# A change to a kernel

A Trainium2 kernel in raw Bass. Each change is traced through the code before it is run; then its result is given, and at the end why.

## The inputs

From the reference program:

~~~python
kernel_name = 'mk_adj_preln_d1_adj_128_b05fe6'
_drawn_inputs = setup_inputs
def setup_inputs(seed: int = 0):
    np.random.seed(seed)
    _w = jnp.asarray
    def _rec_inputs():
        import jax
        import jax.numpy as jnp
        _gk = jax.random.key(seed)
        x = -0.000929 + 1 * jax.random.normal(jax.random.fold_in(_gk, 1), (8192, 128), jnp.float32)
        _a = jax.random.bernoulli(jax.random.fold_in(_gk, 2), 0.000488281, (8192, 8192))
        _a = jnp.logical_or(_a, jnp.swapaxes(_a, -1, -2))
        _a = jnp.logical_or(_a, jnp.eye(8192, dtype=bool))
        adj = _a.astype(jnp.int32)
        return x, adj
    x, adj = _rec_inputs()
    def _L0_gnn_setup():
        import jax, jax.numpy as jnp
        import numpy as np
        N = 8192
        IN_F = 128
        OUT_F = 128
        ALPHA = 0.2
        NEG_INF = -9000000000000000.0
        key = jax.random.key(seed)
        k1, k2, k3, k4 = jax.random.split(key, 4)
        h = jax.random.normal(k1, (N, IN_F), dtype=jnp.float32)
        adj = jax.random.randint(k2, (N, N), 0, 2, dtype=jnp.int32)
        W = jax.random.normal(k3, (IN_F, OUT_F), dtype=jnp.float32) * (1.0 / np.sqrt(IN_F))
        limit = 1.414 * np.sqrt(6.0 / (2 * OUT_F + 1))
        a = jax.random.uniform(k4, (2 * OUT_F, 1), dtype=jnp.float32, minval=-limit, maxval=limit)
        return {'h': h, 'adj': adj, 'W': W, 'a': a}
    _L0_gnn_all = _L0_gnn_setup()
    _L0_gnn_in = {k: v for k, v in _L0_gnn_all.items() if k in ('W', 'a', )}
    del _L0_gnn_all
    return {
        "x": x,
        "adj": adj,
        "L0_gnn_W": _L0_gnn_in["W"],
        "L0_gnn_a": _L0_gnn_in["a"],
    }
def setup_inputs(seed=0):
    import zlib
    import numpy as np
    out = dict(_drawn_inputs(seed))
    spreads = {}
    factors = {}
    for name, (base, spread) in spreads.items():
        noise = np.random.default_rng([zlib.crc32(name.encode()), seed]).standard_normal(out[name].shape)
        drawn = base * np.exp(spread * noise) if base else spread * noise
        out[name] = jnp.asarray(drawn.astype(out[name].dtype))
    for name, factor in factors.items():
        out[name] = (out[name] * factor).astype(out[name].dtype)
    return out
~~~

## The kernel

This version passes the check below. Parts that the changes do not touch are left out, as marked.

~~~python
from contextlib import ExitStack
import concourse.bass as bass
from concourse import mybir
ALU = mybir.AluOpType
ACT = mybir.ActivationFunctionType
AX_X = mybir.AxisListType.X
F32 = mybir.dt.float32
BF16 = mybir.dt.bfloat16
I32 = mybir.dt.int32
U8 = mybir.dt.uint8
P = 128
SLOPE = 0.2
# ... lines 13 to 16 left out
QUAD = 4
SQ = 32
RUN = 256
WORDS = RUN // QUAD
WB = WORDS // SQ
CHUNK = 4 * RUN
STEPS = CHUNK // P
BAND = CHUNK
TILES = BAND // P
UNIT = BAND // 2
BLOCKS = UNIT // SQ
RAW_SLOTS = 4
GATE_SLOTS = 2
WT_SLOTS = 4
GROUP = QUAD
BANK_TILES = 3
def graph_attention(nc, x, adj, w, a, out):
    N, F = x.shape
    NT = N // P
    BANDS = N // BAND
    CHUNKS = N // CHUNK
    UNITS = 2 * CHUNKS
    GROUPS = NT // GROUP
    FD = F + 1
    FE = F + 2
    PAIR = 2 * STEPS
    PAIRS = CHUNKS // 2
    BAND_STEPS = NT
# ... lines 45 to 51 stand in the diff
    r_rows = nc.dram_tensor("r_rows", (NT, P), F32).ap()
    with ExitStack() as ctx:
        def sb(name, shape, dt=F32):
            return ctx.enter_context(nc.sbuf_tensor(name, shape, dt))
        def sem(name):
            return ctx.enter_context(nc.semaphore(name))
        raw = sb("raw", [P, RAW_SLOTS, BLOCKS, RUN], I32)
        gate = sb("gate", [P, GATE_SLOTS, BLOCKS, RUN], U8)
        big = sb("big", [P, N])
        xs = sb("xs", [P, NT, F])
        wh = sb("wh", [P, NT, FE])
        weights = sb("weights", [P, WT_SLOTS, BAND])
        obuf = sb("obuf", [P, BAND])
        turned = big[:, 0:2 * WB * BAND].bitcast(I32).rearrange("p (s w i) -> p s w i", s=2, w=WB)
        turned_bytes = big[:, 0:2 * WB * BAND].bitcast(U8).rearrange("p (s w i b) -> p s w i b", s=2, w=WB, b=QUAD)
        rbc = big[:, 4 * BAND:6 * BAND].rearrange("p (h i) -> p h i", h=2)
# ... lines 68 to 73 stand in the diff
        ones = sb("ones", [P, P])
        tiny = sb("tiny", [P, P], BF16)
        mean_rows = sb("mean_rows", [P, BANK_TILES, FE], BF16)
        piece = sb("piece", [P, 3, F], BF16)
        rest = sb("rest", [P, 2, F])
# ... lines 79 to 84 stand in the diff
        shift = sb("shift", [P, NT])
        total = sb("total", [P, STEPS])
        dif = sb("dif", [P, STEPS])
# ... lines 88 to 110 left out
        ps = ctx.enter_context(nc.psum_tensor("ps", [P, 8, 512], F32))
        acc = [ps[:, 3 * k:3 * k + 3, 0:BANK_TILES * FE].rearrange("p b (t f) -> p b t f", f=FE) for k in range(2)]
        zps = [ps[:, 1:3, :], ps[:, 5:7, :]]
# ... lines 114 to 116 left out
        def last_acc(t, columns):
            at = (t - LAST_GROUPS[last_bank[t] - 3][0]) * FE
            return ps[:, last_bank[t], at:at + columns]
        def xt_bank(g):
            return 0 if g < 2 * EARLY and g % 2 else 7
        def product_banks(g):
            return ps[:, 3 + 2 * (g % 2):5 + 2 * (g % 2), 0:2 * FE]
# ... lines 124 to 135 stand in the diff
        late_ready, seed_ready = sem("late_ready"), sem("seed_ready")
        norm_ready, xn_act, xn_pool = sem("norm_ready"), sem("xn_act"), sem("xn_pool")
        xt_ready, ht_ready = sem("xt_ready"), sem("ht_ready")
# ... lines 139 to 145 stand in the diff
        rden_ready, sums_taken = sem("rden_ready"), sem("sums_taken")
        den_ready, filled, exp_ready = sem("den_ready"), sem("filled"), sem("exp_ready")
        elu_chain, out_ready = sem("elu_chain"), sem("out_ready")
        last_done, last_rden_ready, last_relu = sem("last_done"), sem("last_rden_ready"), sem("last_relu")
        last_exp, last_chain, last_ready = sem("last_exp"), sem("last_chain"), sem("last_ready")
        g_diag, g_spread = sem("g_diag"), sem("g_spread")
        g_adj, g_adj_free = sem("g_adj"), sem("g_adj_free")
        g_scores, g_probs, g_sums = sem("g_scores"), sem("g_probs"), sem("g_sums")
        g_turned, g_copied, g_used = sem("g_turned"), sem("g_copied"), sem("g_used")
        g_rden, g_neg, g_exp, g_out = sem("g_rden"), sem("g_neg"), sem("g_exp"), sem("g_out")
        g_hacc_free = sem("g_hacc_free")
        g_stored = [sem(f"g_stored{k}") for k in range(2)]
# ... lines 158 to 167 left out
        adj_runs = adj.rearrange("(k q w x b) j -> w x b k q j", q=4, w=WB, x=SQ, b=QUAD)
        adj_tiles = adj.rearrange("(k a w y b) j -> a w b y k j", a=4, w=WB, y=SQ, b=QUAD)
        def load_x(eng, k, group):
            part = slice(group * SQ, (group + 1) * SQ)
            eng.dma_start(xs[part, k * STEPS:(k + 1) * STEPS, :].rearrange("p (w b) f -> p w (b f)", b=QUAD),
                          x_runs[group, k]).then_inc(x_in[k], 16)
        def load_unit(eng, band, unit, groups):
            chunk, half = unit // 2, unit % 2
            slot = unit % RAW_SLOTS
            for group in groups:
                first = chunk * CHUNK + group * RUN
# ... lines 179 to 184 stand in the diff
                rows = out_runs[group][:, bass.ds(band, 1), :, :].rearrange("y k w c -> y (k w) c")
                eng.dma_start(rows, obuf[part, :].rearrange("p (w c) -> p w c", w=WB)).then_inc(signal, 16)
        def store_last(eng, h, groups):
            eng.wait_ge(last_ready, len(LAST_GROUPS) if h else 2)
            for group in groups:
                part = slice(group * SQ, (group + 1) * SQ)
                eng.dma_start(out_runs[group][:, BANDS - 1, h, :], obuf[part, h * UNIT:(h + 1) * UNIT]).then_inc(out_done, 16)
        def safe(eng):
            eng.wait_ge(flag_ready, 1)
            return eng.value_load(flag[0:1, 0:1], min_val=0, max_val=1) == 1
        block = ctx.enter_context(nc.Block())
        @block.sync
        def _(sp):
# ... lines 198 to 212 stand in the diff
            def safe_path():
                def band_of_loads(band, half, rows=True):
                    for u in range(UNITS):
                        sp.wait_ge(gate_ready, band * UNITS + (u - RAW_SLOTS + 1))
                        load_unit(sp, band, u, (0, 1))
                        if u == UNITS - 4 and rows:
                            sp.wait_ge(r_stored, 16)
                            sp.wait_ge(weights_ready, band * BAND_STEPS + 1)
                            sp.dma_start(rbc[:, 1 - half, :], r_runs[bass.ds(band + 1, 1), :].to_broadcast([P, BAND]))\
                                .then_inc(r_in, 16)
                        if u == UNITS - 1:
                            sp.wait_ge(out_ready, band)
                            store_band(sp, band - 1, range(4), out_done)
                for u in range(RAW_SLOTS, UNITS):
                    sp.wait_ge(gate_ready, u - RAW_SLOTS + 1)
                    load_unit(sp, 0, u, (0, 1))
                    if u in ROWS_BEHIND:
                        load_rows(ROWS_BEHIND[u], (0, 1))
                band_of_loads(1, 1)
                with sp.Fori(1, BANDS // 2 - 1) as pair:
# ... lines 233 to 235 left out
                band_of_loads(BANDS - 1, 1, rows=False)
                store_last(sp, 0, range(4))
                store_last(sp, 1, (0, 1))
                sp.wait_ge(out_done, (BANDS - 1) * 64 + 128)
# ... lines 240 to 246 stand in the diff
                        sp.wait_ge(g_adj_free, k * TILES + (t + 1))
                        for group in range(4):
                            sp.dma_start(adj_rows[group * SQ:(group + 1) * SQ, :],
                                         adj_tiles[group, t // QUAD, t % QUAD][:, bass.ds(k, 1), :]
                                         .rearrange("y k j -> y (k j)")).then_inc(g_adj, 16)
            with sp.If(safe(sp)):
                safe_path()
                sp.nop()
            with sp.Else():
# ... lines 256 to 259 left out
        def _(pool):
            links = [0]
            def link(ins):
                links[0] += 1
                ins.then_inc(pool_chain, 1)
                pool.wait_ge(pool_chain, links[0])
            link(nc.gpsimd.memset(identf[:, :], 0.0))
            nc.gpsimd.affine_select(out=identf[:, :], in_=identf[:, :], compare_op=ALU.not_equal, fill=1.0,
                                    base=0, pattern=[[-1, P]], channel_multiplier=1).then_inc(consts, 1)
            nc.gpsimd.memset(ones[:, :], 1.0).then_inc(consts, 1)
            nc.gpsimd.memset(tiny[:, :], TINY).then_inc(consts, 1)
            nc.gpsimd.memset(mean_rows[:, :, :], 0.0).then_inc(consts, 1)
            def normalise(n, odd):
                row = [P, GROUP, F]
                t = slice((2 * n + odd) * GROUP, (2 * n + odd + 1) * GROUP)
                to = xn[n % 2][:, odd * GROUP:(odd + 1) * GROUP, :]
                link(nc.gpsimd.tensor_tensor(to, xs[:, t, :], mean[:, t].unsqueeze(2).to_broadcast(row), ALU.subtract))
                nc.gpsimd.tensor_tensor(to, to, scale[:, t].unsqueeze(2).to_broadcast(row), ALU.mult).then_inc(xn_pool, 1)
# ... lines 278 to 282 left out
            def late_variances(n):
                pool.wait_ge(stats_done, 2 * n + 2)
                part = slice(n * STEPS, (n + 1) * STEPS)
# ... lines 286 to 293 left out
                pool.wait_ge(seed_ready, n - EARLY + 1)
# ... lines 295 to 302 left out
                pool.sem_inc(norm_ready, 1)
# ... lines 304 to 311 left out
            def general_path():
                LINKS = 3
                pool.sem_inc(g_hacc_free, 2)
                def finish_tile(k, t):
# ... lines 316 to 325 left out
                    pool.sem_inc(g_hacc_free, 1)
# ... lines 327 to 335 left out
                    for group in range(4):
                        part = slice(group * SQ, (group + 1) * SQ)
                        rows = out_runs[group][:, bass.ds(k, 1), t // QUAD, (t % QUAD) * F:(t % QUAD + 1) * F]
# ... lines 339 to 349 left out
            with pool.Else():
                general_path()
                pool.nop()
# ... lines 353 to 362 stand in the diff
                    if n >= 2:
                        act.wait_ge(xt_ready, 2 * n - 2)
                for u in range(GROUP):
                    t = (2 * n + odd) * GROUP + u
                    ins = nc.scalar.activation(xn[n % 2][:, odd * GROUP + u, :], xs[:, t, :], ACT.Identity,
                                               bias=shift[:, t:t + 1], scale=scale[:, t:t + 1])
                ins.then_inc(xn_act, 1)
            def relu(g):
                act.wait_ge(xt_ready, g + 1)
                if g >= 2:
                    act.wait_ge(wh_done, g - 1)
                nc.scalar.activation(ht[:, g % 2, :], ps[:, xt_bank(g), :], ACT.Relu, scale=NORM,
                                     accum_out=hsum[:, g:g + 1]).then_inc(ht_ready, 1)
            def pairs(columns):
                return columns.rearrange("p (b t) -> p b t", b=2)
            def source_factors(g):
                act.wait_ge(wh_done, g + 1)
                act.wait_ge(bias_ready, 1)
                tiles = slice(g * GROUP, (g + 1) * GROUP)
                s2 = product_banks(g)[:, :, F::FE]
                nc.scalar.activation(pairs(wh[:, tiles, F]), s2, ACT.Exp, bias=bias[:, 0:1], scale=SLOPE)
                nc.scalar.activation(pairs(beta[:, tiles]), s2, ACT.Exp, bias=bias[:, 1:2], scale=1.0 - SLOPE)\
                    .then_inc(d_ready, 1)
            def deviations(n):
                act.wait_ge(var_ready, n + 1)
# ... lines 388 to 407 stand in the diff
                        .then_inc(gate_ready, 1)
                def load_next(band, u):
                    act.wait_ge(gate_ready, band * UNITS + (u + 1))
                    ahead = u + RAW_SLOTS
                    load_unit(act, band + ahead // UNITS, ahead % UNITS, (2, 3))
                def exp_rows(band):
                    act.wait_ge(z_turned, band + 1)
                    nc.scalar.activation(rbc[:, band, :].rearrange("p (b i) -> p b i", b=2), zps[band], ACT.Exp,
                                         scale=SLOPE - 1.0).then_inc(r_ready, 1)
                def store_rows():
                    act.wait_ge(z_turned, 3)
                    nc.scalar.activation(rt[0:NT, :], ps[0:NT, 6, 0:P], ACT.Exp, scale=SLOPE - 1.0).then_inc(rt_ready, 1)
                    act.wait_ge(rt_ready, 1)
                    act.dma_start(r_rows, rt[0:NT, :]).then_inc(r_stored, 16)
                def take_sums(band, half):
# ... lines 423 to 425 left out
                    for t in range(TILES):
                        rows, columns = slice(t * F, (t + 1) * F), acc[half][:, t // BANK_TILES, t % BANK_TILES, 0:F]
                        by = rden[:, half, t // BANK_TILES, t % BANK_TILES:t % BANK_TILES + 1]
                        ins = nc.scalar.activation(hbuf[:, rows], columns, ACT.Copy, scale=by)
                    ins.then_inc(sums_taken, 1)
# ... lines 431 to 442 stand in the diff
                        act.wait_ge(gate_ready, ahead - RAW_SLOTS + 1)
                    load_unit(act, ahead // UNITS, ahead % UNITS, (2, 3))
                    load_rows(ahead)
                def load_rows(u):
                    if u in ROWS_BEHIND:
                        for group in (2, 3):
                            load_x(act, ROWS_BEHIND[u], group)
# ... lines 450 to 473 stand in the diff
                            normalise(3, 1)
                        if u == 4:
                            relu(6)
                        if u == 5:
                            exp_rows(1)
                            relu(7)
                            normalise(4, 0)
                            normalise(4, 1)
# ... lines 482 to 516 left out
                for g, tiles in enumerate(LAST_GROUPS):
# ... lines 518 to 522 left out
                    for t in tiles:
                        ins = nc.scalar.activation(ebuf[:, t * F:(t + 1) * F], last_acc(t, F), ACT.Exp,
                                                   scale=last_rden[:, t:t + 1])
# ... lines 526 to 532 stand in the diff
                    if n > EARLY:
                        normalise(n, 0)
                        normalise(n, 1)
                    relu(2 * n)
                    relu(2 * n + 1)
                def tile_of_rows(tile, half):
                    act.wait_ge(g_scores, tile + 1)
                    act.wait_ge(g_hacc_free, tile + 1)
                    nc.scalar.activation(scores, scores, ACT.Exp, bias=nmax[:, 0:1],
# ... lines 542 to 545 left out
                    nc.scalar.activation(g_n, g_n, ACT.Exp).then_inc(g_exp, 1)
                act.sem_inc(g_sums, 2)
# ... lines 548 to 558 left out
        def _(dve):
            links = [0]
            def link(ins):
                links[0] += 1
                ins.then_inc(dve_chain, 1)
                dve.wait_ge(dve_chain, links[0])
            def statistics(n, part):
                dve.wait_ge(x_in[n], 64)
                for u in range(part * GROUP, (part + 1) * GROUP):
                    t = n * STEPS + u
                    ins = nc.vector.bn_stats(stats[:, t, :], xs[:, t, :])
                ins.then_inc(stats_done, 1)
            def variances(n):
                dve.wait_ge(stats_done, 2 * n + 2)
                part = slice(n * STEPS, (n + 1) * STEPS)
# ... lines 574 to 578 left out
                link(nc.vector.scalar_tensor_tensor(dif[:, :], dif[:, :], F / 4, dif[:, :], ALU.mult, ALU.mult))
                nc.vector.scalar_tensor_tensor(var[:, :], var[:, :], F * LN_EPS, dif[:, :], ALU.add, ALU.add)\
                    .then_inc(var_ready, 1)
            def deviations(n):
                part = slice(n * STEPS, (n + 1) * STEPS)
                dve.wait_ge(std_ready, n + 1)
                link(nc.vector.reciprocal(scale[:, part], scale[:, part]))
                link(nc.vector.scalar_tensor_tensor(shift[:, part], total[:, :], -0.5, scale[:, part], ALU.mult, ALU.mult))
                dve.sem_inc(norm_ready, 1)
            def seeds(n):
# ... lines 589 to 608 stand in the diff
            nc.vector.tensor_scalar(bias[:, 1:2], bound[:, 0:1], SLOPE - 1.0, None, ALU.mult).then_inc(bias_ready, 1)
# ... lines 610 to 615 stand in the diff
            def safe_path():
                def take_products(g):
                    dve.wait_ge(d_ready, g + 1)
                    tiles = slice(g * GROUP, (g + 1) * GROUP)
                    source = product_banks(g).rearrange("p b (t f) -> p b t f", f=FE)
                    to = wh[:, tiles, :].rearrange("p (b t) f -> p b t f", b=2)
                    nc.vector.tensor_tensor(to[:, :, :, 0:F], source[:, :, :, 0:F],
                                            to[:, :, :, F:FD].to_broadcast([P, 2, 2, F]), ALU.mult)
                    nc.vector.tensor_copy(to[:, :, :, FD], source[:, :, :, FD]).then_inc(wh_ready, 1)
# ... lines 625 to 629 left out
                def z_of_tiles(first, count, groups):
                    dve.wait_ge(wh_ready, groups)
                    part = slice(first, first + count)
# ... lines 633 to 639 left out
                def mean_in_pieces():
# ... lines 641 to 647 left out
                    link(nc.vector.tensor_scalar(piece[:, 0, :], piece[:, 0, :], identf[:, 0:1], None, ALU.mult))
                    link(nc.vector.scalar_tensor_tensor(piece[:, 1, :], piece[:, 1, :], identf[:, 1:2], piece[:, 0, :],
                                                        ALU.mult, ALU.add))
                    link(nc.vector.scalar_tensor_tensor(piece[:, 2, :], piece[:, 2, :], identf[:, 2:3], piece[:, 1, :],
                                                        ALU.mult, ALU.add))
                    nc.vector.tensor_copy(mean_rows[:, :, 0:F],
                                          piece[:, 2, :].unsqueeze(1).to_broadcast([P, BANK_TILES, F]))
                    nc.vector.tensor_copy(mean_rows[:, :, F], identf[:, 0:1].to_broadcast([P, BANK_TILES]))\
                        .then_inc(mean_rows_ready, 1)
# ... lines 657 to 667 stand in the diff
                    nc.vector.scalar_tensor_tensor(
                        weights[:, v % WT_SLOTS, 0:UNIT], rbc[:, 0, 0:UNIT], beta[:, v:v + 1],
                        turned_bytes[:, 0, v // QUAD, 0:UNIT, v % QUAD], ALU.max, ALU.mult).then_inc(half_ready, 1)
                def weigh_other_half(v):
                    dve.wait_ge(weights_used, v + 1)
                    nc.vector.scalar_tensor_tensor(
                        weights[:, v % WT_SLOTS, UNIT:BAND], rbc[:, 0, UNIT:BAND], beta[:, v:v + 1],
                        turned_bytes[:, 0, v // QUAD, UNIT:BAND, v % QUAD], ALU.max, ALU.mult).then_inc(weights_ready, 1)
# ... lines 676 to 681 left out
                def steps(band, half, pair, first=False, last=False):
                    for u in range(PAIR):
                        chunk, v = u // STEPS, u % STEPS
                        if v == 0:
                            dve.wait_ge(turned_ready, band * UNITS + pair * 4 + (2 * chunk + 2))
                        weigh(band, half, pair * PAIR + u, v, chunk)
                        if v in (3, 6) and not (last and chunk == 1):
                            ahead = 2 * chunk + 1 + v // 3
                            dve.wait_ge(gate_ready, band * UNITS + pair * 4 + (ahead + 1))
# ... lines 691 to 707 left out
                def fill_empty(band):
# ... lines 709 to 711 left out
                    for t in range(TILES):
                        rows = slice(t * F, (t + 1) * F)
                        ins = nc.vector.scalar_tensor_tensor(
# ... lines 715 to 731 left out
                def turn_ahead(u):
                    dve.wait_ge(gate_ready, u + 1)
                    turn_unit(u % GATE_SLOTS, u // 2 % 2, u % 2).then_inc(turned_ready, 1)
                def first_chunk():
                    dve.wait_ge(r_ready, 1)
                    dve.wait_ge(turned_ready, 1)
# ... lines 738 to 751 stand in the diff
                        if v == 3:
                            z_of_tiles(TILES, TILES, 4)
                        if v in (4, 6):
                            statistics(4, v // 2 - 2)
# ... lines 756 to 758 left out
                def first_band():
                    first_chunk()
                    for c in range(1, CHUNKS):
                        for v in range(STEPS):
                            if v == 0:
                                dve.wait_ge(turned_ready, 2 * c + 2)
# ... lines 765 to 775 stand in the diff
                            if (c, v) == (CHUNKS - 2, 2):
                                sum_of_rows()
                            if (c, v) == (CHUNKS - 2, 7):
                                z_of_tiles(2 * TILES, NT - 2 * TILES, GROUPS)
                            if (c, v) == (CHUNKS - 1, 2):
# ... lines 781 to 794 left out
                def last_band(band):
                    def columns_of(g):
                        return slice(LAST_GROUPS[g][0] * F, (LAST_GROUPS[g][-1] + 1) * F)
                    def divide(g):
                        tiles = LAST_GROUPS[g]
                        dve.wait_ge(last_done, g + 1)
                        nc.vector.reciprocal(last_rden[:, tiles[0]:tiles[-1] + 1],
                                             ps[:, last_bank[tiles[0]], F:len(tiles) * FE:FE]).then_inc(last_rden_ready, 1)
                    def add_rows(g):
                        tiles, c = LAST_GROUPS[g], columns_of(g)
                        dve.wait_ge(last_relu, g + 1)
                        rows = xs[:, band * TILES + tiles[0]:band * TILES + tiles[-1] + 1, :]
# ... lines 807 to 825 left out
                    divide(4)
                    finish(2)
                    add_rows(3)
# ... lines 829 to 842 stand in the diff
                for band in range(2, BANDS - 2):
                    band_of_weights(band, band % 2)
                band_of_weights(BANDS - 2, 0)
                band_of_weights(BANDS - 1, 1, last=True)
                last_band(BANDS - 1)
            def general_path():
                links[0] = common
                def take_products(g):
                    dve.wait_ge(wh_done, g + 1)
                    tiles = slice(g * GROUP, (g + 1) * GROUP)
                    nc.vector.tensor_copy(wh[:, tiles, :].rearrange("p (b t) f -> p b (t f)", b=2), product_banks(g))\
                        .then_inc(wh_ready, 1)
# ... lines 855 to 862 left out
                dve.wait_ge(wh_ready, GROUPS)
                row = [P, GROUP, P]
                eye = identf[:, :].unsqueeze(1).to_broadcast(row)
                dve.sem_inc(g_adj_free, 1)
                for k in range(2, RAW_SLOTS):
                    dve.wait_ge(raw_in[k], 64)
# ... lines 869 to 881 left out
                def tile_of_rows(tile, half):
# ... lines 883 to 889 left out
                    for t in range(NT):
                        columns = scores[:, t * P:(t + 1) * P].rearrange("p (a y) -> p a y", a=4)
                        k, v, b = t // TILES, t % TILES // QUAD, t % QUAD
                        ins = nc.vector.scalar_tensor_tensor(columns, adj_columns[:, k, v, b], 0.0, columns,
# ... lines 894 to 897 left out
                    for t in range(NT):
                        columns = scores[:, t * P:(t + 1) * P].rearrange("p (a y) -> p a y", a=4)
                        k, v, b = t // TILES, t % TILES // QUAD, t % QUAD
                        ins = nc.vector.tensor_tensor(columns, columns, adj_columns[:, k, v, b].bitcast(F32), ALU.add)
                    chained(5, ins)
                    dve.sem_inc(g_adj_free, 1)
# ... lines 904 to 918 left out
                general_path()
                dve.nop()
# ... lines 921 to 932 stand in the diff
                n, odd = g // 2, g % 2
                if g == 0 or n > EARLY:
                    pe.wait_ge(xn_act, 1 if g == 0 else 2 * (n - EARLY) + odd)
                else:
                    pe.wait_ge(xn_pool, g if g > 1 else 1)
                if g >= 2:
                    pe.wait_ge(ht_ready, g - 1 if g < 2 * EARLY else g)
                for u in range(GROUP):
                    ins = nc.tensor.transpose(ps[:, xt_bank(g), u * P:(u + 1) * P],
                                              xn[g // 2 % 2][:, g % 2 * GROUP + u, :], identf[:, :])
                ins.then_inc(xt_ready, 1)
            def products(g):
                pe.wait_ge(wa_ready, 1)
                pe.wait_ge(ht_ready, g + 1)
                if g >= 2:
                    pe.wait_ge(wh_ready, g - 1)
                for u in range(GROUP):
                    ins = nc.tensor.matmul(product_banks(g)[:, u // 2, u % 2 * FE:(u % 2 + 1) * FE],
                                           ht[:, g % 2, u * P:(u + 1) * P], wext[:, :], start=True, stop=True)
                ins.then_inc(wh_done, 1)
            turn(0)
            turn(1)
            def safe_path():
# ... lines 956 to 962 left out
                def turn_all_z():
                    pe.wait_ge(z_ready, 3)
                    nc.tensor.transpose(ps[0:NT, 6, 0:P], zcol[:, :], identf[:, :]).then_inc(z_turned, 1)
                def mean_row():
                    pe.wait_ge(hmean_ready, 1)
                    nc.tensor.matmul(ps[:, 7, 0:F], hmean[:, :], wext[:, 0:F], start=True, stop=True).then_inc(mwh_done, 1)
# ... lines 969 to 987 left out
                def multiply_half(v, half, ready, signal):
                    pe.wait_ge(ready, v + 1)
                    for t in range(half * QUAD, (half + 1) * QUAD):
                        ins = nc.tensor.matmul(acc[0][:, t // BANK_TILES, t % BANK_TILES, 0:FD],
                                               weights[:, v % WT_SLOTS, t * P:(t + 1) * P], wh[:, v, 0:FD],
# ... lines 993 to 1014 stand in the diff
                    for c in range(1, CHUNKS):
# ... lines 1016 to 1026 stand in the diff
                                pe.wait_ge(r_ready, 2)
                                products(6)
                                products(7)
                            if 3 <= c < CHUNKS - 1 and u == 2:
                                products(2 * c + 2)
                                products(2 * c + 3)
                            if (c, u) == (CHUNKS - 2, 5):
                                mean_row()
                            if (c, u) == (CHUNKS - 1, 2):
# ... lines 1036 to 1049 left out
                def last_band_of_products():
# ... lines 1051 to 1060 left out
                    for g, tiles in enumerate(LAST_GROUPS):
                        for u in range(STEPS - LAST_STEPS, STEPS):
                            if g == 0:
                                pe.wait_ge(weights_ready, (BANDS - 1) * BAND_STEPS + (CHUNKS - 1) * STEPS + (u + 1))
                            for t in tiles:
                                ins = last_step(CHUNKS - 1, u, t, u == STEPS - 1)
                        ins.then_inc(last_done, 1)
                def band_of_products(band, half):
                    if not isinstance(band, int) or band > 1:
                        pe.wait_ge(sums_taken, band - 1)
                    chunk_of_products(band, 0, half, start=True)
# ... lines 1072 to 1084 stand in the diff
                first_band()
                band_of_products(1, 1)
                with pe.Fori(1, BANDS // 2 - 1) as pair:
# ... lines 1088 to 1091 left out
            def general_path():
                products(0)
                products(1)
# ... lines 1095 to 1097 left out
                pe.wait_ge(wh_ready, GROUPS)
                pe.sem_inc(g_used, WT_SLOTS)
# ... lines 1100 to 1126 left out
            pe.sem_inc(weights_used, WT_SLOTS)
# ... lines 1128 to 1152 left out
~~~

## The check

Each version is built for the chip and then run in the instruction-level simulator with its race detector on. The run must end, and the outputs must be finite and agree with the reference within bounds. A version can fail by a data race, a semaphore race, a deadlock, NaN or inf, wrong values, a read of memory that it has not written, or a refusal by the build. The simulator fills memory that was never written with NaN and refuses most reads of bytes that still belong to an earlier tile.

## Change 1, to the kernel above

~~~diff
--- before.py
+++ after.py
@@ -45,7 +45,7 @@
     GATHER = QUAD
     EARLY = 2
     AHEAD = 2
-    ROWS_BEHIND = {0: 3, 2: 4, 4: 5, 6: 6, 8: 7}
+    ROWS_BEHIND = {2: 4, 4: 5, 6: 6, 8: 7}
     NORM = float(F) ** 0.5
     assert F == P and BANDS % 2 == 0 and BANDS == CHUNKS and UNITS % RAW_SLOTS == 0 and STEPS % WT_SLOTS == 0
     assert STEPS == 2 * GROUP and TILES == WB * QUAD
@@ -68,6 +68,7 @@
         hbuf = big[:, 6 * BAND:7 * BAND]
         ebuf = big[:, 7 * BAND:8 * BAND]
         s2_all = big
+        a_row = weights[0:1, 0, 0:2 * F]
         xn = [hbuf.rearrange("p (t f) -> p t f", f=F), obuf[:, :].rearrange("p (t f) -> p t f", f=F)]
         ht = ebuf.rearrange("p (s c) -> p s c", s=2)
         identf = sb("identf", [P, P])
@@ -79,6 +80,7 @@
         wext = sb("wext", [P, FE])
         wt = sb("wt", [P, P])
         a21 = sb("a21", [P, 2])
+        spare = sb("spare", [P, 1])
         stats = sb("stats", [P, NT, 6])
         mean = sb("mean", [P, NT])
         scale = sb("scale", [P, NT])
@@ -124,12 +126,14 @@
         w_in, a_in = sem("w_in"), sem("a_in")
         x_in = [sem(f"x_in{k}") for k in range(CHUNKS)]
         raw_in = [sem(f"raw_in{k}") for k in range(RAW_SLOTS)]
+        unit0_in = sem("unit0_in")
+        UNIT0_PIECES = 4 * QUAD
         r_stored, r_in = sem("r_stored"), sem("r_in")
         out_done = sem("out_done")
         consts = sem("consts")
         dve_chain, pool_chain, stats_done = sem("dve_chain"), sem("pool_chain"), sem("stats_done")
-        wt_turned, wt_ready, wa_done, wa_ready = (
-            sem("wt_turned"), sem("wt_ready"), sem("wa_done"), sem("wa_ready"))
+        wt_turned, a_turned, wt_ready, wa_done, wa_ready = (
+            sem("wt_turned"), sem("a_turned"), sem("wt_ready"), sem("wa_done"), sem("wa_ready"))
         squares_ready, norms_done, bias_ready, flag_ready = (
             sem("squares_ready"), sem("norms_done"), sem("bias_ready"), sem("flag_ready"))
         var_ready, std_ready, bound_ready = sem("var_ready"), sem("std_ready"), sem("bound_ready")
@@ -139,7 +143,7 @@
         wh_done, d_ready, wh_ready = sem("wh_done"), sem("d_ready"), sem("wh_ready")
         hmean_ready, mwh_done, mean_rows_ready = sem("hmean_ready"), sem("mwh_done"), sem("mean_rows_ready")
         z_ready, z_turned, r_ready, rt_ready = sem("z_ready"), sem("z_turned"), sem("r_ready"), sem("rt_ready")
-        first_gates, first_half = sem("first_gates"), sem("first_half")
+        word_gates = sem("word_gates")
         half_ready, half_used = sem("half_ready"), sem("half_used")
         gate_ready, turned_ready = sem("gate_ready"), sem("turned_ready")
         weights_ready, weights_used = sem("weights_ready"), sem("weights_used")
@@ -179,6 +183,16 @@
                 rows = adj_runs[half][:, :, bass.ds(band, 1), :, first:first + RUN]
                 eng.dma_start(raw[group * SQ:(group + 1) * SQ, slot, :, :].rearrange("p (b q) j -> p b q j", q=4),
                               rows.rearrange("x b k q j -> x b (k q) j")).then_inc(raw_in[slot], 16)
+        def load_first_unit(eng, group, parts):
+            for b in parts:
+                rows = adj_runs[0][:, b, 0, :, group * RUN:(group + 1) * RUN]
+                eng.dma_start(raw[group * SQ:(group + 1) * SQ, 0, b * 4:(b + 1) * 4, :], rows).then_inc(unit0_in, 16)
+        def landed(band, u):
+            slot = u % RAW_SLOTS
+            return band * (UNITS // RAW_SLOTS * 64) + (u // RAW_SLOTS + (1 if slot else 0)) * 64
+        def load_w(eng, h):
+            part = slice(h * P // 2, (h + 1) * P // 2)
+            eng.dma_start(wext[part, 0:F], w[part, :]).then_inc(w_in, 16)
         def store_band(eng, band, groups, signal):
             for group in groups:
                 part = slice(group * SQ, (group + 1) * SQ)
@@ -198,15 +212,15 @@
             def load_rows(k, groups):
                 for group in groups:
                     load_x(sp, k, group)
-            sp.dma_start(wext[:, 0:F], w).then_inc(w_in, 16)
-            for group in (0, 1):
-                load_x(sp, 0, group)
-            for k in range(2):
-                sp.dma_start(a21[:, 1 - k:2 - k], a[k * F:(k + 1) * F, :]).then_inc(a_in, 16)
-            for k in range(1, EARLY + 1):
-                for group in (0, 1):
-                    load_x(sp, k, group)
-            for u in range(RAW_SLOTS):
+            load_rows(0, (0, 1))
+            load_w(sp, 0)
+            load_rows(1, (0, 1))
+            sp.dma_start(a_row, a.rearrange("f o -> o f")).then_inc(a_in, 16)
+            load_first_unit(sp, 0, range(QUAD))
+            load_first_unit(sp, 1, range(QUAD))
+            load_rows(2, (0, 1))
+            load_rows(3, range(4))
+            for u in range(1, RAW_SLOTS):
                 load_unit(sp, 0, u, (0, 1))
                 if u in ROWS_BEHIND:
                     load_rows(ROWS_BEHIND[u], (0, 1))
@@ -240,7 +254,8 @@
             def general_path():
                 for k in range(EARLY + 1 + RAW_SLOTS // 2, CHUNKS):
                     load_rows(k, range(4))
-                for k in range(RAW_SLOTS):
+                sp.wait_ge(unit0_in, UNIT0_PIECES * 16)
+                for k in range(1, RAW_SLOTS):
                     sp.wait_ge(raw_in[k], 64)
                 with sp.Fori(0, BANDS) as k:
                     for t in range(TILES):
@@ -353,10 +368,13 @@
             pool.nop()
         @block.scalar
         def _(act):
-            for k in range(EARLY + 1):
-                for group in (2, 3):
-                    load_x(act, k, group)
-            load_unit(act, 0, 0, (2, 3))
+            for group in (2, 3):
+                load_x(act, 0, group)
+            load_w(act, 1)
+            for group in (2, 3):
+                load_x(act, 1, group)
+            load_first_unit(act, 2, range(QUAD))
+            load_first_unit(act, 3, (0, 1))
             def normalise(n, odd):
                 if odd == 0:
                     act.wait_ge(norm_ready, n + 1)
@@ -388,20 +406,21 @@
                 part = slice(n * STEPS, (n + 1) * STEPS)
                 nc.scalar.activation(scale[:, part], var[:, :], ACT.Sqrt).then_inc(std_ready, 1)
             deviations(0)
+            load_first_unit(act, 3, (2, 3))
+            normalise(0, 0)
+            for group in (2, 3):
+                load_x(act, 2, group)
             act.wait_ge(norms_done, 1)
             nc.scalar.activation(bound[:, :], ps[:, 1, 0:2], ACT.Sqrt, scale=float(F)).then_inc(bound_ready, 1)
-            normalise(0, 0)
-            for group in (2, 3):
-                load_x(act, 3, group)
-            load_unit(act, 0, 1, (2, 3))
+            relu(0)
             deviations(1)
-            relu(0)
             relu(1)
-            load_unit(act, 0, 2, (2, 3))
+            load_unit(act, 0, 1, (2,))
+            act.wait_ge(consts, 4)
+            nc.scalar.activation(spare[:, :], ones[:, 0:1], ACT.Exp)
             def safe_path():
                 def form_gates(band, u):
-                    turn = u // RAW_SLOTS + 1
-                    act.wait_ge(raw_in[u % RAW_SLOTS], band * (UNITS // RAW_SLOTS * 64) + turn * 64)
+                    act.wait_ge(raw_in[u % RAW_SLOTS], landed(band, u))
                     if not isinstance(band, int) or band * UNITS + u >= GATE_SLOTS:
                         act.wait_ge(turned_ready, band * UNITS + (u - GATE_SLOTS + 1))
                     nc.scalar.activation(gate[:, u % GATE_SLOTS, :, :], raw[:, u % RAW_SLOTS, :, :], ACT.Sign)\
@@ -431,12 +450,6 @@
                 def exp_sums(band):
                     act.wait_ge(filled, band + 1)
                     nc.scalar.activation(ebuf, hbuf, ACT.Exp).then_inc(exp_ready, 1)
-                def first_words():
-                    act.wait_ge(raw_in[0], 64)
-                    nc.scalar.activation(gate[:, 0, :, 0:P], raw[:, 0, :, 0:P], ACT.Sign).then_inc(first_gates, 1)
-                    act.wait_ge(first_gates, 1)
-                    act.wait_ge(first_half, 1)
-                    act.sem_inc(gate_ready, 1)
                 def load_ahead(u):
                     ahead = u + AHEAD
                     if ahead >= RAW_SLOTS:
@@ -450,24 +463,25 @@
                 def first_band():
                     source_factors(0)
                     source_factors(1)
-                    first_words()
-                    load_rows(2)
+                    load_unit(act, 0, 1, (3,))
                     exp_rows(0)
                     relu(2)
                     relu(3)
-                    load_ahead(1)
+                    load_unit(act, 0, 2, (2, 3))
+                    load_rows(2)
+                    act.wait_ge(word_gates, 2)
+                    act.sem_inc(gate_ready, 1)
                     for u in range(1, UNITS):
                         form_gates(0, u)
-                        if 2 <= u < UNITS - 1:
+                        if u < UNITS - 1:
                             load_ahead(u)
                         n = u // 2
                         if u == 1:
                             source_factors(2)
                             source_factors(3)
                             relu(4)
-                        if u == 2:
+                        if u == 3:
                             relu(5)
-                        if u == 3:
                             source_factors(4)
                             source_factors(5)
                             normalise(3, 0)
@@ -526,7 +540,9 @@
                     ins.then_inc(last_exp, 1)
                 store_last(act, 1, (2, 3))
             def general_path():
-                load_unit(act, 0, 3, (2, 3))
+                load_unit(act, 0, 1, (3,))
+                for u in range(2, RAW_SLOTS):
+                    load_unit(act, 0, u, (2, 3))
                 for group in (2, 3):
                     load_x(act, 4, group)
                 for n in range(1, CHUNKS):
@@ -589,20 +605,27 @@
                 dve.wait_ge(late_ready, n - EARLY + 1)
                 link(nc.vector.tensor_scalar(seed[:, :], late_var[:, :].bitcast(I32), 1, None, ALU.arith_shift_right))
                 nc.vector.tensor_scalar(seed[:, :], seed[:, :], -1, 0x5F3759DF, ALU.mult, ALU.add).then_inc(seed_ready, 1)
-            dve.wait_ge(wt_turned, 1)
-            nc.vector.tensor_copy(wt[:, :], ps[:, 4, 0:P]).then_inc(wt_ready, 1)
+            def gate_words(part):
+                dve.wait_ge(unit0_in, UNIT0_PIECES * 16)
+                words = slice(part * P, (part + 1) * P)
+                nc.vector.tensor_scalar(gate[:, 0, :, words], raw[:, 0, :, words], 0, None, ALU.is_gt)\
+                    .then_inc(word_gates, 1)
             for part in range(2):
                 statistics(0, part)
             variances(0)
+            dve.wait_ge(wt_turned, 1)
+            nc.vector.tensor_copy(wt[:, :], ps[:, 4, 0:P]).then_inc(wt_ready, 1)
+            dve.wait_ge(a_turned, 1)
+            nc.vector.tensor_copy(a21[:, :], ps[:, 5, 0:2]).then_inc(wt_ready, 1)
+            deviations(0)
+            statistics(1, 0)
             dve.wait_ge(wa_done, 1)
-            link(nc.vector.tensor_copy(wext[:, F:FE], ps[:, 5, 0:2]))
+            link(nc.vector.tensor_copy(wext[:, F:FE], ps[:, 6, 0:2]))
             dve.sem_inc(wa_ready, 1)
             v = wext[:, F:FD]
             nc.vector.scalar_tensor_tensor(squares[:, 0:1], v, 0.0, v, ALU.max, ALU.mult)
             nc.vector.scalar_tensor_tensor(squares[:, 1:2], v, 0.0, v, ALU.min, ALU.mult).then_inc(squares_ready, 1)
-            deviations(0)
-            for part in range(2):
-                statistics(1, part)
+            statistics(1, 1)
             variances(1)
             dve.wait_ge(bound_ready, 1)
             nc.vector.tensor_scalar(bias[:, 0:1], bound[:, 0:1], -SLOPE, None, ALU.mult)
@@ -610,6 +633,7 @@
             link(nc.vector.tensor_tensor(spread[:, :], bound[:, 0:1], bound[:, 1:2], ALU.add))
             nc.vector.tensor_scalar(flag[:, :], spread[:, :], SAFE_SPREAD, None, ALU.is_le).then_inc(flag_ready, 1)
             deviations(1)
+            gate_words(0)
             for part in range(2):
                 statistics(EARLY, part)
             common = links[0]
@@ -657,11 +681,6 @@
                 def turn_unit(slot, chunk, half):
                     words = gate[:, slot, :, :].bitcast(I32).rearrange("p k (w y) -> p w k y", w=WB)
                     return nc.vector.transpose(turned[:, chunk, :, half * UNIT:(half + 1) * UNIT], words)
-                def second_words():
-                    dve.wait_ge(raw_in[0], 64)
-                    words = slice(P, 2 * P)
-                    nc.vector.tensor_scalar(gate[:, 0, :, words], raw[:, 0, :, words], 0, None, ALU.is_gt)\
-                        .then_inc(first_half, 1)
                 def weigh_half(v):
                     if v >= WT_SLOTS:
                         dve.wait_ge(half_used, v - WT_SLOTS + 1)
@@ -738,14 +757,16 @@
                     for v in range(STEPS):
                         weigh_half(v)
                         if v == 1:
-                            statistics(3, 0)
-                        if v == 3:
-                            statistics(3, 1)
+                            take_products(1)
+                        if v == 2:
+                            seeds(EARLY)
+                        if v in (4, 6):
+                            statistics(3, v // 2 - 2)
                     turn_ahead(1)
                     dve.wait_ge(turned_ready, 2)
                     for v in range(STEPS):
                         weigh_other_half(v)
-                        if v == 1:
+                        if v == STEPS - 1:
                             seeds(3)
                         if v in (2, 3):
                             take_products(v)
@@ -765,11 +786,11 @@
                             weigh(0, 0, c * STEPS + v, v, c % 2)
                             if v in (3, 6):
                                 turn_ahead(2 * c + 1 + v // 3)
-                            if c == 1 and v in (1, 2):
-                                take_products(v + 3)
+                            if c == 1 and v in (2, 3):
+                                take_products(v + 2)
                             if c >= 2 and c + 1 < CHUNKS and v in (5, 6):
                                 take_products(2 * c + v - 3)
-                            if c + 3 < CHUNKS and v == (0 if c == 1 else 1):
+                            if c + 3 < CHUNKS and v == (6 if c == 1 else 1):
                                 seeds(c + 3)
                             if c + 4 < CHUNKS and v in (2, 4):
                                 statistics(c + 4, v // 2 - 1)
@@ -829,14 +850,11 @@
                     finish(3)
                     add_rows(4)
                     finish(4)
-                second_words()
                 z_of_products(0)
                 z_of_products(1).then_inc(z_ready, 1)
                 take_products(0)
-                take_products(1)
-                seeds(EARLY)
-                dve.wait_ge(first_gates, 1)
-                dve.wait_ge(first_half, 1)
+                gate_words(1)
+                dve.wait_ge(word_gates, 2)
                 turn_unit(0, 0, 0).then_inc(turned_ready, 1)
                 first_band()
                 band_of_weights(1, 1)
@@ -921,12 +939,21 @@
             dve.nop()
         @block.tensor
         def _(pe):
+            def warm(count):
+                for k in range(count):
+                    nc.tensor.matmul(ps[:, 2, 0:BANK_TILES * FE], tiny[:, :],
+                                     mean_rows[:, :, :].rearrange("p t f -> p (t f)"), start=True, stop=True)
             pe.wait_ge(consts, 4)
-            pe.wait_ge(w_in, 16)
+            pe.wait_ge(w_in, 32)
             nc.tensor.transpose(ps[:, 4, 0:P], wext[:, 0:F], identf[:, :]).then_inc(wt_turned, 1)
-            pe.wait_ge(wt_ready, 1)
-            pe.wait_ge(a_in, 32)
-            nc.tensor.matmul(ps[:, 5, 0:2], wt[:, :], a21[:, :], start=True, stop=True).then_inc(wa_done, 1)
+            pe.wait_ge(a_in, 16)
+            for k in range(2):
+                ins = nc.tensor.matmul(ps[:, 5, 1 - k:2 - k], a_row[:, k * F:(k + 1) * F], ones[0:1, 0:1],
+                                       start=True, stop=True)
+            ins.then_inc(a_turned, 1)
+            pe.wait_ge(wt_ready, 2)
+            nc.tensor.matmul(ps[:, 6, 0:2], wt[:, :], a21[:, :], start=True, stop=True).then_inc(wa_done, 1)
+            warm(5)
             pe.wait_ge(squares_ready, 1)
             nc.tensor.matmul(ps[:, 1, 0:2], ones[:, :], squares[:, :], start=True, stop=True).then_inc(norms_done, 1)
             def turn(g):
@@ -993,22 +1020,21 @@
                                                start=v == 0 and t % BANK_TILES == 0, stop=False, skip_group_check=True)
                     ins.then_inc(signal, 1)
                 def first_chunk():
-                    pe.wait_ge(wh_ready, 2)
+                    pe.wait_ge(wh_ready, 1)
                     pe.wait_ge(ht_ready, 4)
                     for v in range(STEPS):
+                        if v == QUAD:
+                            pe.wait_ge(wh_ready, 2)
                         if v == 2:
                             products(2)
                         if v == 4:
                             products(3)
-                        if v == 6:
-                            turn(4)
                         multiply_half(v, 0, half_ready, half_used)
                     for v in range(STEPS):
-                        if v == 1:
+                        if v == 4:
+                            turn(4)
+                        if v == 7:
                             turn(5)
-                        if v == 6:
-                            products(4)
-                            products(5)
                         multiply_half(v, 1, weights_ready, weights_used)
                 def first_band():
                     first_chunk()
@@ -1016,11 +1042,14 @@
                         pe.wait_ge(wh_ready, 2 * c + 2)
                         for u in range(STEPS):
                             n = c + EARLY
-                            if u == 1 and n < CHUNKS:
+                            if (c, u) == (1, 0):
+                                products(4)
+                                products(5)
+                            if u == (3 if c == 1 else 1) and n < CHUNKS:
                                 turn(2 * n)
-                            if u == 5 and n < CHUNKS:
+                            if u == (6 if c == 1 else 5) and n < CHUNKS:
                                 turn(2 * n + 1)
-                            if (c, u) == (1, 3):
+                            if (c, u) == (1, 4):
                                 pe.wait_ge(wh_ready, 6)
                                 turn_z(1)
                             if (c, u) == (1, 7):
@@ -1072,13 +1101,9 @@
                     with pe.Fori(1, CHUNKS - 1) as chunk:
                         chunk_of_products(band, chunk, half)
                     chunk_of_products(band, CHUNKS - 1, half, stop=True)
-                def warm(count):
-                    for k in range(count):
-                        nc.tensor.matmul(ps[:, 2, 0:BANK_TILES * FE], tiny[:, :],
-                                         mean_rows[:, :, :].rearrange("p t f -> p (t f)"), start=True, stop=True)
                 products(0)
                 products(1)
-                warm(16)
+                warm(4)
                 turn_z(0)
                 turn(2)
                 turn(3)
~~~

### Trace

1. Hunks in order.
- `ROWS_BEHIND` loses `0: 3`.
- `a_row` aliases `weights[0:1, 0, 0:256]`; `spare` adds 4 bytes per partition.
- New `unit0_in`, `a_turned`, `word_gates`; `first_gates` and `first_half` go.
- New helpers `load_first_unit`, `landed`, `load_w`.
- SP: new load order, `a` as one row, rows 3 whole; its general wait is on `unit0_in` plus `raw_in[1..3]`.
- ACT: w half, unit 0 in pieces, moved relu and normalise, an Exp into `spare`, `landed`, later unit loads, `word_gates`, relu(5) at u=3.
- DVE: `gate_words`, the reordered setup, `a21` from bank 5, wa from bank 6; products, seeds and statistics move.
- PE: `warm` up front, K=1 matmuls into bank 5, wa in bank 6, turn(4..7), products(4,5) and turn_z(1) move.

2. Weight vector. `a_row` is [1,256]. The matmul with k takes lhsT [1,128] and rhs `ones[0:1, 0:1]`, giving [128,1] in column `1 - k` of bank 5. The old DMA put `a[k*F:]` in `a21[:, 1 - k:2 - k]`, the same place. The second start clears written-bits over bank 5, and the PSUM page of the Trainium skill says the data stays, so both columns survive. `ones` is covered by `consts` 4 and `a_row` by `a_in` 16 from its single DMA. Operands are SBUF and the output PSUM fp32: legal.

3. Does `weigh_half(0)` overwrite `a_row` too early? DVE itself passes `dve.wait_ge(a_turned, 1)` first, and that is on the second matmul. The DMA finished before PE read. Ordered.

4. `w_in` gets 16 from SP and 16 from ACT, and PE waits for 32, the full sum. `wt_ready` rises twice, both from DVE; PE waits for 2, covering `wt` and `a21`. Products(1) later writes banks 5 and 6, after `wa_ready`, so after DVE's copies out of both. `warm(5)` writes bank 2 from `tiny` and `mean_rows` (`consts` 4), 390 columns; turn_z(0) is later on PE. Norms use bank 1.

5. Unit 0 pieces: SP 4+4, ACT group 2 gives 4, group 3 gives 2+2, total 16, so 256 increments; the wait is 256. Shape: `adj_runs[0][:, b, 0, :, cols]` is [32,4,256] into blocks 4b to 4b+3, matching `(b q)` of `load_unit`. All 16 blocks and four partition groups are covered.

6. `landed`: unit 0 no longer counts in `raw_in[0]`. Unit 4 gives 64, unit 12 gives 192, band 1 unit 0 gives 256 (three earlier loads plus its own). Slot 1: unit 1 gives 64, band 1 unit 1 gives 320. All agree.

7. Is each load issued once? Safe ACT: unit 1 group 2 is common and group 3 is in first_band; unit 2 (2,3) precedes the loop; unit 3 comes from load_ahead(1), now inside the loop at u=1. General ACT: unit 1 group 3, then units 2 and 3. Rows 3 are all on SP; rows 4 come from SP behind unit 2 and ACT `load_rows(2)`, or the general load; rows 2 are SP (0,1) plus ACT (2,3). Each `x_in` reaches 64.

8. Gate slot 0: DVE writes words 0..127 in the common part and 128..255 in the safe part, then waits `word_gates` 2 before the turn. ACT also waits for 2 before `act.sem_inc(gate_ready, 1)`, so unit 4 cannot land in raw slot 0 while DVE reads it. form_gates(0,2) waits `turned_ready` 1 before rewriting gate slot 0.

9. Setup cycle? DVE deviations(0) needs ACT's first Sqrt, which needs `var_ready` 1, already given. ACT then normalises and waits `norms_done`; PE needs `squares_ready`, which needs wa. DVE gets there after statistics(1,0). relu(0) needs turn(0), after norms on PE. ACT deviations(1) needs variances(1), which DVE reaches before its `bound_ready` wait. No cycle. variances(1) overwrites `var` and `total` only after deviations(0) waited `std_ready` and linked its read of `total`.

10. First half of chunk 0. DVE: take_products(0), turn, `r_ready` 1, then weigh_half(0), (1), take_products(1), (2), seeds(2). PE v=0..3 uses wh tiles 0..3, covered by `wh_ready` 1; v=4 waits `wh_ready` 2. Beta of tiles 4..7 is covered by `d_ready` 2 inside take_products(1). products(2) needs `wh_ready` 1 and `ht_ready` 3; products(3) needs 2 and 4. statistics(3) still precede statistics(4), so `stats_done` keeps its meaning. Bank 0 is free by `ht_ready` 4 before acc[0] starts.

11. Second half: can the later turn(4) stall DVE? ACT at u=1 runs form_gates, load_ahead, source_factors(2), (3), then relu(4) needing `xt_ready` 5. PE issues turn(4) before v=4, needing `weights_ready` 4 and `xn_pool` 4. weigh_other_half(0..3) need `weights_used` up to 4, the initial credit. take_products(2), (3) need source factors that precede relu(4). seeds(2) already ran. Turns of units 2 and 3 lie in left-out lines after the `statistics(4, ...)` branch. `turn_ahead(2)` needs form_gates(0,2), hence relu(4), so it is safe from v=3 onward; its exact place is not shown and nothing is guessed about it.

12. turn(5) at v=7 needs `ht_ready` 5 (relu(4)) and `weights_ready` 7. ACT reaches relu(5) at u=3 after form_gates(0,3), whose `turned_ready` 2 is already met. PE (1,0) products(4), (5) need `ht_ready` 5 and 6 and `wh_ready` 3 and 4: available. ACT source_factors(4), (5) follow. normalise(3,0) needs `norm_ready` 4, from seeds(3) at v=7, which follows weigh_other_half(7); its `late_ready` 2 rests on statistics(3), done in the first half.

13. Chunk 1. DVE take_products(4), (5) at v=2, 3 match `d_ready` 5, 6. turn_ahead(4) at v=3 needs form_gates(0,4), behind normalise(3): fine. PE turn(6) at u=3 needs `xn_act` 2. turn_z(1) at u=4 needs `wh_ready` 6, given at DVE v=3, protecting banks 5 and 6. DVE v=6 turn_ahead(5) needs relu(6), which needs turn(6), which needs only weights through v=2. turn(7) at u=6 needs `ht_ready` 7 from relu(6). exp_rows(1) and relu(7) follow; products(6), (7) at u=7 wait `r_ready` 2 and `ht_ready` 8. seeds(4) at v=6 feeds normalise(4), which comes after relu(7). No cycle.

14. Remaining names. `spare` is written once and never read; its input `ones` is behind `consts` 4. `norm_ready` from Pool for n=2 needs `stats_done` 6, after deviations(1) on DVE, so the two incrementers stay ordered. Space grows by one column.

15. Weighing. Every printed count and order closes. The riskiest new access is `a_row` inside `weights`, closed by `dve.wait_ge(a_turned, 1)`; next is unit 0 without `raw_in[0]`, closed by `landed` and the 256 wait. The remaining doubt is the unseen turn_ahead(2) place and Pool lines. The forecast is a pass.

Verdict before the run: it passes the check (chance of passing: 82 in 100).

### Result

The version passed the check.

## Why change 1 passed

A near version failed with a semaphore race:

~~~text
SemaphoreRace: Activation (I-1919) increments semaphore 154:gate_ready from 1 to 2 and is not ordered after SP (I-93)'s wait for it >= 1, which can be met by DVE (I-3175) (incremented it to 1) and also by this update: on hardware the wait may pass after either.
~~~

From that version to this one:

~~~diff
--- before.py
+++ after.py
@@ -470,4 +470,6 @@
                     load_unit(act, 0, 2, (2, 3))
                     load_rows(2)
+                    act.wait_ge(word_gates, 2)
+                    act.sem_inc(gate_ready, 1)
                     for u in range(1, UNITS):
                         form_gates(0, u)
@@ -854,5 +856,4 @@
                 gate_words(1)
                 dve.wait_ge(word_gates, 2)
-                dve.sem_inc(gate_ready, 1)
                 turn_unit(0, 0, 0).then_inc(turned_ready, 1)
                 first_band()
~~~

The change lets DVE form both halves of unit 0's gates, so ACT no longer computes anything that the first `gate_ready` increment stands for. That increment tells SP, waiting in `safe_path` on `sp.wait_ge(gate_ready, u - RAW_SLOTS + 1)` with u = 4, that raw slot 0 may be reloaded. It must mean unit 0.

The passing code has ACT run `act.wait_ge(word_gates, 2)`, then `act.sem_inc(gate_ready, 1)`, and only then `form_gates(0, 1)`. Unit 0's increment and the next one therefore come from one engine in that order, and a count of 1 proves that DVE finished both `gate_words`.

The near version let DVE do `dve.sem_inc(gate_ready, 1)`. `form_gates(0, 1)` has no `turned_ready` wait, because 1 is below `GATE_SLOTS`, so nothing put ACT's increment behind DVE's. The message names exactly this: ACT's step from 1 to 2 is not ordered after SP's wait for >= 1, which DVE or ACT could meet.

The rule behind the message: an increment that a wait does not count, but that could meet it instead, must be ordered after that wait or after the increments that the wait counted. If ACT came first on a chip, SP could refill raw slot 0 while DVE read it (not run). The kernel before the change was kept right by `first_words`, where ACT also waited for DVE before its own `gate_ready` increment.

The trace in hindsight. The forecast was right. Step 8 decided it: it quotes ACT's wait for `word_gates` 2 before `act.sem_inc(gate_ready, 1)` and draws the consequence for raw slot 0. It does not say why the increment sits on ACT ahead of `form_gates(0, 1)`, and step 15 ranks `a_row` and `unit0_in` as riskier while leaving `gate_ready` out.



Step 11 rested on left-out lines for where the turns of units 2 and 3 stand. The pass settles in the simulator, for the path that ran, the doubt of step 15 over that place and over the unseen Pool lines.

To carry over. When work moves between engines but its completion count stays on a shared semaphore, check which engine makes each increment, and that the next increment cannot come before it and meet the same wait.
